# A change to a kernel

A Trainium2 kernel in raw Bass. Each change is traced through the code before it is run; then its result is given, and at the end why.

## The inputs

From the reference program:

~~~python
kernel_name = 'mk_gnn_ffn_d4_gnn_r16_d9afd5'
~~~

The reference program's inputs, by name, type and shape:

~~~text
x: float32 [625, 512]
src: int32 [20000]
dst: int32 [20000]
edge_type_32: int32 [20000]
edge_weight: float32 [20000]
edge_weight1: float32 [20000, 1]
L0_gnn_weight: float32 [8, 512, 512]
L0_gnn_bias: float32 [512]
L0_ffn_Wg: float32 [512, 16]
L0_ffn_bg: float32 [16]
L0_ffn_We: float32 [16, 512, 512]
L0_ffn_be: float32 [16, 512]
L1_gnn_W_conv: float32 [512, 128]
L1_gnn_b_conv: float32 [128]
L1_gnn_W_lin: float32 [128, 512]
L1_gnn_b_lin: float32 [512]
L1_ffn_gate_weight: float32 [1, 512, 8]
L1_ffn_experts: float32 [8, 512, 512]
L2_gnn_bases: float32 [8, 512, 512]
L2_gnn_w_comp: float32 [32, 8]
L2_gnn_h_bias: float32 [512]
L2_ffn_W_ih: float32 [4, 2048, 512]
L2_ffn_W_hh: float32 [4, 2048, 512]
L2_ffn_b_ih: float32 [4, 2048]
L2_ffn_b_hh: float32 [4, 2048]
L2_ffn_W_sel: float32 [4, 1536]
L2_ffn_b_sel: float32 [4]
L3_gnn_W1: float32 [512, 1024]
L3_gnn_att_src1: float32 [4, 256]
L3_gnn_att_dst1: float32 [4, 256]
L3_gnn_b1: float32 [1024]
L3_gnn_W2: float32 [1024, 1024]
L3_gnn_att_src2: float32 [4, 256]
L3_gnn_att_dst2: float32 [4, 256]
L3_gnn_b2: float32 [1024]
L3_gnn_fcW: float32 [1024, 512]
L3_gnn_fcb: float32 [512]
L3_ffn_r_w1: float32 [512, 128]
L3_ffn_r_b1: float32 [128]
L3_ffn_r_w2: float32 [128, 3]
L3_ffn_r_b2: float32 [3]
L3_ffn_wq0: float32 [512, 512]
L3_ffn_wk0: float32 [512, 512]
L3_ffn_wv0: float32 [512, 512]
L3_ffn_wo0: float32 [512, 512]
L3_ffn_wq1: float32 [512, 512]
L3_ffn_wk1: float32 [512, 256]
L3_ffn_wv1: float32 [512, 256]
L3_ffn_wo1: float32 [512, 512]
L3_ffn_wq2: float32 [512, 512]
L3_ffn_wk2: float32 [512, 64]
L3_ffn_wv2: float32 [512, 64]
L3_ffn_wo2: float32 [512, 512]
~~~

## The kernel

This version passes the check below. Parts that the changes do not touch are left out, as marked.

~~~python
from contextlib import ExitStack
import concourse.bass as bass
from concourse import mybir
from concourse.alu_op_type import AluOpType as ALU
F32 = mybir.dt.float32
F16 = mybir.dt.float16
BF16 = mybir.dt.bfloat16
U32 = mybir.dt.uint32
I32 = mybir.dt.int32
ACT = mybir.ActivationFunctionType
X_AXIS = mybir.AxisListType.X
RMAX = bass.bass_isa.ReduceOp.absmax
N = 625
D = 512
R = 125
NT = N // R
# ... lines 17 to 24 left out
def allocate(nc, ctx, I):
    B = Buffers()
    B.I = I
    def sb(name, shape, dt):
        return ctx.enter_context(nc.sbuf_tensor(name, shape, dt))
    def sem(name):
        return ctx.enter_context(nc.semaphore(name))
    B.x = sb("x", [R, NT, D], F32)
    B.xn_full = sb("xn", [128, NT * D], F32)
    B.xn = B.xn_full[0:R, :].rearrange("p (j d) -> p j d", j=NT)
    B.xnT = sb("xnT", [128, KC * N], F32)
    B.ident = sb("ident", [128, 128], F32)
    B.iota_h = sb("iota_h", [R, N], F16)
    B.iota_f = sb("iota_f", [R, N], F32)
    B.ones = sb("ones", [128, 128], F32)
    B.zero = sb("zero", [128, 512], BF16)
    B.srci = sb("srci", [R, ET], I32)
    B.w = sb("w", [R, ET], F32)
    B.srcf = sb("srcf", [R, ET], F32)
    B.dstf = sb("dstf", [R, ET], F32)
    B.cnt = sb("cnt", [R, NT, N], F32)
    B.wdeg = sb("wdeg", [R, NT], F32)
    B.stats = sb("ln_stats_sb", [R, NT, 6], F32)
    B.mv = sb("ln_mv", [R, NT, 2], F32)
    B.var = sb("ln_var_sb", [R, NT], F32)
# ... lines 50 to 57 stand in the diff
    I = B.I
    with ExitStack() as ctx:
# ... lines 60 to 64 left out
            sp.dma_start(B.ident[:], I["c_ident"]).then_inc(loaded, 16)
            sp.wait_ge(loaded, 32)
# ... lines 67 to 73 stand in the diff
                           allow_small_or_imprecise_dtypes=True)
            nc.gpsimd.iota(B.iota_h[:], [[1, N]], base=0, channel_multiplier=0,
                           allow_small_or_imprecise_dtypes=True)
def inverse_root(nc, dve, out, v, root, step, base):
    nc.vector.reciprocal(out, root).then_inc(step, 1)
    dve.wait_ge(step, base + 1)
    nc.vector.tensor_tensor(root, out, out, ALU.mult).then_inc(step, 1)
    dve.wait_ge(step, base + 2)
    nc.vector.scalar_tensor_tensor(out=root, in0=root, scalar=-0.5, in1=v, op0=ALU.mult,
                                   op1=ALU.mult).then_inc(step, 1)
    dve.wait_ge(step, base + 3)
# ... lines 85 to 90 stand in the diff
    B.ln_calls += 1
# ... lines 92 to 102 stand in the diff
            inverse_root(nc, dve, B.rstd[:], B.var[:], B.root[:], B.ln_rstd, 4 * call)
            for j in range(NT):
                nc.vector.tensor_scalar(B.xn[:, j, :], B.x[:, j, :], B.mv[:, j, 0:1], B.rstd[:, j:j + 1],
                                        ALU.subtract, ALU.mult).then_inc(B.ln_norm, 1)
        @block.tensor
        def _(pe):
            for j in range(NT):
                pe.wait_ge(B.ln_norm, base + j + 1)
# ... lines 111 to 113 left out
                t.then_inc(B.ln_turn, 1)
        @block.scalar
        def _(act):
            act.wait_ge(B.ln_var, call + 1)
            nc.scalar.activation(B.root[:], B.var[:], ACT.Sqrt).then_inc(B.ln_sqrt, 1)
            for j in range(NT):
                act.wait_ge(B.ln_turn, base + j + 1)
                nc.scalar.copy(B.xnT[:].rearrange("p (c n) -> p c n", c=KC)[:, :, j * R:(j + 1) * R],
                               B.bank[j][:, 0:KC * R].rearrange("p (c n) -> p c n", c=KC)).then_inc(B.ln_xnT, 1)
def count_edges(nc, ctx, B):
    I = B.I
    def sb(name, shape, dt):
        return here.enter_context(nc.sbuf_tensor(name, shape, dt))
    def sem(name):
        return nc.alloc_semaphore(name)
    (loaded, cast, wsplit, hot_ready, hot_used, wcols, done) = [
        sem("cnt_" + n) for n in "loaded cast wsplit hot_ready hot_used wcols done".split()]
    evac = sem("cnt_evac")
    S = N + 3
    TAIL = S - 512
    with ExitStack() as here:
# ... lines 135 to 143 left out
        def _(sp):
            for dst, name in ((B.srci, "src"), (dsti, "dst"), (B.w, "edge_weight")):
# ... lines 146 to 151 stand in the diff
            nc.vector.tensor_copy(w3[:, :, 0], B.w[:]).then_inc(wsplit, 1)
            dve.wait_ge(wsplit, 1)
# ... lines 154 to 160 left out
            def hots(k, b):
# ... lines 162 to 165 left out
                nc.vector.tensor_copy(hot_s[:, b, N:S], w3[:, bass.ds(k, 1), :]).then_inc(hot_ready, 1)
# ... lines 167 to 174 left out
            for m in range(NT):
                nc.vector.tensor_copy(B.cnt[:, m, 0:512], B.bank[m][0:R, :]).then_inc(evac, 1)
                nc.vector.tensor_copy(B.cnt[:, m, 512:N], tail(m)[:, 0:N - 512]).then_inc(evac, 1)
                nc.vector.tensor_reduce(B.wdeg[:, m:m + 1], tail(m)[:, N - 512:TAIL], X_AXIS, ALU.add).then_inc(evac, 1)
        @block.tensor
        def _(pe):
            for i in range(7):
                nc.tensor.matmul(B.bank[i][0:R, :], B.zero[0:R, 0:R], B.zero[0:R, :], start=True, stop=False)
            def add(k, b):
# ... lines 184 to 195 left out
def chebyshev(nc, ctx, B):
    I = B.I
    K = I["L0_gnn_weight"].shape[0]
    def sb(name, shape, dt):
        return here.enter_context(nc.sbuf_tensor(name, shape, dt))
    def sem(name):
        return nc.alloc_semaphore(name)
    (w_loaded0, w_loaded1, bias_loaded, deg_done, dinv_step, row_done, lap_step, xw_done, prod_done, b_ready,
     half_ready, w_used, fin, root_done, rsqrt_step) = [sem("cheb_" + n) for n in (
# ... lines 205 to 208 left out
    with ExitStack() as here:
# ... lines 210 to 217 left out
        bk = sb("cheb_b", [R, 3, NT, D], F32)
# ... lines 219 to 221 left out
        def _(sp):
            sp.dma_start(bias[:], I["L0_gnn_bias"].rearrange("(a d) -> a d", a=1)).then_inc(bias_loaded, 16)
# ... lines 224 to 229 left out
        def _(dve):
# ... lines 231 to 254 left out
            for k in reversed(range(K)):
                for m in range(NT):
# ... lines 257 to 259 left out
                    if k == 0:
                        nc.vector.tensor_tensor(bk[:, 0, m, :], p, bk[:, 2, m, :], ALU.subtract).then_inc(fin, 1)
                    elif k >= K - 2:
                        nc.vector.tensor_copy(bk[:, k % 3, m, :], p).then_inc(b_ready, 1)
                    else:
                        dve.wait_ge(b_ready, NT * (K - 1 - k) + m)
                        nc.vector.tensor_tensor(bk[:, k % 3, m, :], p, bk[:, (k + 2) % 3, m, :],
                                                ALU.subtract).then_inc(b_ready, 1)
                if k == 1:
                    for m in range(NT):
                        dve.wait_ge(b_ready, NT * (K - 2) + m + 1)
                        nc.vector.tensor_scalar(half[:, m, :], bk[:, 1, m, :], 0.5, None,
# ... lines 272 to 278 stand in the diff
            nc.scalar.activation(root[:], deg[:], ACT.Sqrt).then_inc(root_done, 1)
        @block.tensor
        def _(pe):
# ... lines 282 to 291 left out
            pe.wait_ge(bias_loaded, 16)
# ... lines 293 to 322 left out
def route_expert(nc, ctx, B):
    I = B.I
    EX = I["L0_ffn_Wg"].shape[1]
    def sb(name, shape, dt):
        return here.enter_context(nc.sbuf_tensor(name, shape, dt))
    def sem(name):
        return nc.alloc_semaphore(name)
    (g_loaded, e_loaded, mean_ready, logit_done, top_step, exp_done, picked, gate_ready, gate_wide, gate_kept,
     prod_done) = [sem("route_" + n) for n in (
# ... lines 332 to 334 left out
    with ExitStack() as here:
# ... lines 336 to 348 left out
        pick = sb("route_pick", [1, 8], U32)
# ... lines 350 to 353 left out
        def _(sp):
            sp.dma_start(wg[:], I["L0_ffn_Wg"].rearrange("(c p) e -> p c e", p=128)).then_inc(g_loaded, 16)
            sp.dma_start(bg[:], I["L0_ffn_bg"].rearrange("(a e) -> a e", a=1)).then_inc(g_loaded, 16)
            sp.wait_ge(picked, 1)
# ... lines 358 to 360 left out
            sp.dma_start(be[:], I["L0_ffn_be"][bass.ds(e, 1), :]).then_inc(e_loaded, 16)
        @block.vector
        def _(dve):
            nc.vector.tensor_reduce(total[:], xnT, X_AXIS, ALU.add).then_inc(top_step, 1)
# ... lines 365 to 367 left out
            nc.vector.tensor_copy(logit[:], B.bank[0][0:1, 0:EX]).then_inc(top_step, 1)
# ... lines 369 to 376 left out
            nc.vector.max_index(pick[:], best[:], score[:]).then_inc(picked, 1)
# ... lines 378 to 380 left out
            dve.wait_ge(gate_kept, 1)
# ... lines 382 to 388 stand in the diff
            nc.scalar.activation(score[:], logit[:], ACT.Exp, bias=neg_top[:], accum_out=total_e[:]
                                 ).then_inc(exp_done, 1)
        @block.tensor
        def _(pe):
            pe.wait_ge(g_loaded, 32)
            pe.wait_ge(mean_ready, 1)
            o = B.bank[0][0:1, 0:EX]
# ... lines 396 to 410 left out
SLOTS = 16
LOT = 4
AHEAD = 2
def gcn(nc, ctx, B):
    I = B.I
    H = I["L1_gnn_W_conv"].shape[1]
    def sb(name, shape, dt):
        return here.enter_context(nc.sbuf_tensor(name, shape, dt))
    def sem(name):
        return nc.alloc_semaphore(name)
    (loaded, deg_step, root_done, rsqrt_step, h_done, h_scaled, h_stored, idx_kept, hot_ready,
     hot_used, agg_done, agg_kept, bias_ready, bias_done, out_done) = [sem("gcn_" + n) for n in (
         "loaded deg_step root_done rsqrt_step h_done h_scaled h_stored idx_kept hot_ready "
         "hot_used agg_done agg_kept bias_ready bias_done out_done").split()]
    gathered = [sem(f"gcn_gathered{i}") for i in range(SLOTS)]
    idx_ready = [sem(f"gcn_idx_ready{i}") for i in range(SLOTS // LOT)]
    h_dram = nc.dram_tensor("gcn_h_rows", (N, H), F32, kind="Internal").ap()
    xnT = B.xnT[:].rearrange("p (c n) -> p c n", c=KC)
    with ExitStack() as here:
# ... lines 430 to 441 left out
        rows = sb("gcn_rows", [R, SLOTS, H], F32)
# ... lines 443 to 466 left out
        def _(dve):
            nc.vector.memset(idx_all[:, ET:ET + AHEAD * LOT], 0).then_inc(idx_kept, 1)
            nc.vector.tensor_copy(idx_all[:, 0:ET], B.srci[:]).then_inc(idx_kept, 1)
            nc.vector.tensor_scalar(deg[:], B.wdeg[:], 1.0, None, ALU.add).then_inc(deg_step, 1)
# ... lines 471 to 481 left out
            def hots(k, b):
                nc.vector.tensor_scalar(hot[:, b, :], B.iota_f[:], B.dstf[:, bass.ds(k, 1)],
                                        B.w[:, bass.ds(k, 1)], ALU.is_equal, ALU.mult).then_inc(hot_ready, 1)
# ... lines 485 to 488 left out
            with dve.Fori(0, ET // SLOTS) as g:
                for i in range(SLOTS):
                    k = g * SLOTS + i
                    dve.wait_ge(hot_used, k + 1)
                    if i % LOT == 0:
                        at = (i + AHEAD * LOT) % SLOTS
                        nc.vector.tensor_copy(idx[:, at:at + LOT], idx_all[:, bass.ds(k + AHEAD * LOT, LOT)]
                                              ).then_inc(idx_ready[at // LOT], 1)
# ... lines 497 to 501 left out
            for m in range(NT):
                dve.wait_ge(out_done, m + 1)
                nc.vector.scalar_tensor_tensor(out=B.x[:, m, :], in0=B.bank[2 + m][0:R, :],
                                               scalar=dinv[:, m:m + 1], in1=B.x[:, m, :], op0=ALU.mult,
                                               op1=ALU.add).then_inc(deg_step, 1)
# ... lines 507 to 513 stand in the diff
            nc.scalar.activation(root[:], deg[:], ACT.Sqrt).then_inc(root_done, 1)
        @block.tensor
# ... lines 516 to 549 left out
def choose_experts(nc, ctx, B):
    I = B.I
    EX = I["L1_ffn_experts"].shape[0]
    ROUNDS = -(-(N // EX) // 8)
    SPARE = 8 * ROUNDS - N // EX
    def sb(name, shape, dt):
        return here.enter_context(nc.sbuf_tensor(name, shape, dt))
    def sem(name):
        return nc.alloc_semaphore(name)
    (g_loaded, w_loaded0, w_loaded1, logit_done, step, sum_done, gates_ready, gatesT_done, pick_step, taken_ready,
     taken_done, prod_done, added) = [sem("choose_" + n) for n in (
# ... lines 561 to 564 left out
    with ExitStack() as here:
# ... lines 566 to 594 left out
        def _(dve):
# ... lines 596 to 599 left out
            for it in range(SINKHORN_ITERS):
                dve.wait_ge(sum_done, it + 1)
                nc.vector.tensor_reduce(by_e[:], B.bank[6][0:R, 0:NT * EX].rearrange("p (j e) -> p e j", j=NT),
                                        X_AXIS, ALU.add).then_inc(step, 1)
# ... lines 604 to 608 left out
                nc.vector.tensor_reduce(by_n[:], gates[:], X_AXIS, ALU.add).then_inc(step, 1)
# ... lines 610 to 616 left out
            nc.vector.tensor_copy(left[:, 0:500], B.bank[0][0:EX, 0:500]).then_inc(pick_step, 1)
            nc.vector.tensor_copy(left[:, 500:N], B.bank[1][0:EX, 0:R]).then_inc(pick_step, 1)
# ... lines 619 to 630 left out
            nc.vector.tensor_tensor(order[:], took[:], over_n(B.iota_f[:, 1:EX + 1]), ALU.mult).then_inc(pick_step, 1)
# ... lines 632 to 636 left out
            nc.vector.tensor_tensor(coef[:], coef[:], took[:], ALU.mult).then_inc(pick_step, 1)
            dve.wait_ge(pick_step, n + 5)
# ... lines 639 to 644 stand in the diff
                    if e > 0:
# ... lines 646 to 652 stand in the diff
            for m in range(NT):
                for c in range(KC):
                    last = nc.tensor.matmul(B.bank[5][0:R, m * EX:(m + 1) * EX], xnT[:, c, m * R:(m + 1) * R],
                                            wg[:, c, :], start=(c == 0), stop=(c == KC - 1))
            last.then_inc(logit_done, 1)
            for it in range(SINKHORN_ITERS):
                pe.wait_ge(gates_ready, it + 1)
                nc.tensor.matmul(B.bank[6][0:R, 0:NT * EX], B.ones[0:R, 0:R],
# ... lines 661 to 672 left out
            for e in range(EX):
                pe.wait_ge(w_loaded[e % 2], 16 * (e // 2 + 1))
                for m in range(NT):
                    i = e * NT + m
                    if i >= 8:
                        pe.wait_ge(added, i - 7)
# ... lines 679 to 688 left out
        B.largest = largest
# ... lines 690 to 695 left out
def relational_rows(nc, ctx, B):
# ... lines 697 to 704 left out
    def sb(name, shape, dt):
        return here.enter_context(nc.sbuf_tensor(name, shape, dt))
    def sem(name):
        return nc.alloc_semaphore(name)
    (comp_loaded, mix_ready, filled, kept_v, kept_a, last_stored, base_looked) = [sem("rel_" + n) for n in (
        "comp_loaded mix_ready filled kept_v kept_a last_stored base_looked").split()]
    w_loaded = [sem(f"rel_w_loaded{b}") for b in range(NB)]
    z_loaded = [sem(f"rel_z_loaded{m}") for m in range(NT)]
    z_stored = [sem(f"rel_z_stored{i}") for i in range(4)]
    h_stored = [sem(f"rel_h_stored{i}") for i in range(3)]
    z_dram = nc.dram_tensor("rel_z", (NG + 1, NB, GROUP, D), F32, kind="Internal").ap()
    B.rel_h = nc.dram_tensor("rel_h", (N * NR, D), F32, kind="Internal").ap()
# ... lines 717 to 887 left out
BUFS = 4
def relational_sum(nc, ctx, B):
# ... lines 890 to 892 left out
    def sb(name, shape, dt):
        return here.enter_context(nc.sbuf_tensor(name, shape, dt))
    def sem(name):
        return nc.alloc_semaphore(name)
# ... lines 897 to 902 left out
    with ExitStack() as here:
# ... lines 904 to 909 left out
        rows = sb("sum_rows", [R, SLOTS, D], F32)
        parts = sb("sum_parts", [R, BUFS, 2, D], F16)
# ... lines 912 to 939 left out
        def _(dve):
# ... lines 941 to 944 left out
            nc.vector.scalar_tensor_tensor(out=idxf[:], in0=B.srcf[:], scalar=float(NR), in1=idxf[:],
                                           op0=ALU.mult, op1=ALU.add).then_inc(idx_step, 1)
# ... lines 947 to 969 left out
            nc.vector.tensor_scalar(code[:, 0:1], expo[:], -1.0, 268.0, ALU.mult, ALU.add).then_inc(scale_step, 1)
            nc.vector.tensor_scalar(code[:, 1:2], expo[:], -14.0, None, ALU.add).then_inc(scale_step, 1)
# ... lines 972 to 976 left out
            with dve.Fori(0, ET // SLOTS) as g:
                for i in range(SLOTS):
                    k = dve.snap(g * SLOTS + i)
                    dve.wait_ge(used, k + 1)
                    if i % LOT == 0:
                        at = (i + AHEAD * LOT) % SLOTS
                        nc.vector.tensor_copy(idx[:, at:at + LOT], idx_all[:, bass.ds(k + AHEAD * LOT, LOT)]
                                              ).then_inc(idx_ready[at // LOT], 1)
# ... lines 985 to 987 left out
                    nc.vector.scalar_tensor_tensor(out=parts[:, i % BUFS, 1, :], in0=rows[:, i, :],
                                                   scalar=norm[:, bass.ds(k, 1)], in1=parts[:, i % BUFS, 0, :],
                                                   op0=ALU.mult, op1=ALU.subtract).then_inc(lo_ready, 1)
            dve.wait_ge(bias_done, 1)
            for m in range(NT):
                nc.vector.tensor_tensor(B.x[:, m, :], B.x[:, m, :], B.bank[NT][0:R, :], ALU.add
                                        ).then_inc(scale_step, 1)
            for m in range(NT):
# ... lines 996 to 1002 stand in the diff
            with act.Fori(0, ET // SLOTS) as g:
                for i in range(SLOTS):
# ... lines 1005 to 1010 left out
                    nc.scalar.activation(parts[:, i % BUFS, 0, :], rows[:, i, :], ACT.Copy,
                                         scale=norm[:, bass.ds(k, 1)]).then_inc(hi_ready, 1)
        @block.tensor
        def _(pe):
# ... lines 1015 to 1020 left out
            with pe.Fori(0, ET // SLOTS) as g:
                for i in range(SLOTS):
                    pe.wait_ge(lo_ready, g * SLOTS + i + 1)
                    pe.wait_ge(hot_ready, g * SLOTS + i + 1)
                    for m in range(NT):
                        for a in range(2):
                            last = nc.tensor.matmul(B.bank[m][0:R, :], hot[:, i % BUFS, m * R:(m + 1) * R],
                                                    parts[:, i % BUFS, a, :], start=False, stop=False)
                    last.then_inc(used, 1)
            for m in range(NT):
                nc.tensor.matmul(B.bank[m][0:R, :], B.zero[0:R, 0:R], B.zero[0:R, :], start=False, stop=True
                                 ).then_inc(done, 1)
STEPS = N
CELLS = 4
GC = D // 128 * 4
GATES = 4
# ... lines 1037 to 1043 stand in the diff
FIRST_MAX = 10
SCALE_TILE = 43
# ... lines 1046 to 1051 left out
        def sb(name, shape, dt):
            return here.enter_context(nc.sbuf_tensor("lstm_" + name, shape, dt))
# ... lines 1054 to 1063 left out
def lstm_inputs(nc, ctx, B, L):
    I = B.I
    def sb(name, shape, dt):
        return here.enter_context(nc.sbuf_tensor("xg_" + name, shape, dt))
    def sem(name):
        return nc.alloc_semaphore("xg_" + name)
    (b_loaded, w_bias, bias_step, bias_stored, counts_kept, done, hi_ready, rest_ready, mid_ready, lo_ready, lx_done,
     lx_kept, lx_stored, max_step, max_all, scale_step, scale_ready, high_ready, low_ready) = [sem(n) for n in (
         "b_loaded w_bias bias_step bias_stored counts_kept done hi_ready rest_ready mid_ready lo_ready lx_done "
         "lx_kept lx_stored max_step max_all scale_step scale_ready high_ready low_ready").split()]
    w_loaded = [sem(f"w_loaded{i}") for i in range(2)]
    piece_loaded = [sem(f"piece_loaded{i}") for i in range(PIECES)]
    stored = [sem(f"stored{i}") for i in range(4)]
    GROUPS = GATES * 4
    TILES = GROUPS * NT
    PER = BLOCKS // PIECES
    B.xg = nc.dram_tensor("lstm_xg", (GROUPS, STEPS, 3, 512), BF16, kind="Internal").ap()
    B.bias = nc.dram_tensor("lstm_bias", (GROUPS, 3, 512), BF16, kind="Internal").ap()
    B.lx = nc.dram_tensor("lstm_lx", (STEPS, CELLS), F32, kind="Internal").ap()
    B.cnt_kept = nc.dram_tensor("lstm_cnt", (R, NT, N), F32, kind="Internal").ap()
    xnT = B.xnT[:].rearrange("p (c n) -> p c n", c=KC)
    parts = B.cnt[:].rearrange("p j n -> p (j n)").bitcast(BF16)[:, 0:4 * 3 * 512].rearrange(
# ... lines 1086 to 1091 left out
    with ExitStack() as here:
# ... lines 1093 to 1206 left out
        def _(act):
            def keep_hi(i):
# ... lines 1209 to 1213 left out
                nc.scalar.copy(parts[:, i % 4, 0], B.bank[i % 6][0:R, :]).then_inc(hi_ready, 1)
            def keep_mid(i):
                act.wait_ge(rest_ready, i + 1)
                nc.scalar.copy(parts[:, i % 4, 1], rest[:, i % 2]).then_inc(mid_ready, 1)
# ... lines 1218 to 1252 left out
def lstm_steps(nc, ctx, B, L):
    I = B.I
    def sb(name, shape, dt):
# ... lines 1256 to 1265 stand in the diff
    part_f = (0, B.bank[0], done_f, summed_f)
    part_g = (1, B.bank[1], done_g, summed_g)
    part_i = (2, B.bank[2], done_i, summed_i)
    part_o = (3, B.bank[3], done_o, summed_o)
    parts = (part_f, part_g, part_i, part_o)
    score = B.bank[4][0:1, 0:8]
# ... lines 1272 to 1279 stand in the diff
        top = sb("top", [1, 8], F32)
        pick = sb("pick", [1, 8], U32)
        summed = sb("summed", [128, GC], F32)
        act_out = sb("act_out", [128, GC], F32)
        tc = sb("tc", [128, 4], F32)
        h_weight = sb("h_weight", [128, CELLS, KC], F32)
# ... lines 1286 to 1304 stand in the diff
            sp.dma_start(B.cnt[:], B.cnt_kept).then_inc(counts_back, 16)
            sp.wait_ge(counts_back, 16)
# ... lines 1307 to 1313 stand in the diff
            def keep(t, n):
                pool.wait_ge(h_ready, n)
                nc.gpsimd.tensor_copy(L.h[:, bass.ds(t * 4, 4)], state[:, 4:8]).then_inc(h_kept, 1)
            keep(0, 1)
            with pool.Fori(1, STEPS) as t:
# ... lines 1319 to 1327 stand in the diff
                act.wait_ge(summed_g, n)
                nc.scalar.activation(act_out[:, 4:8], summed[:, 4:8], ACT.Tanh, scale=L.inv[:, 0:1]
                                     ).then_inc(tanh_g, 1)
                act.wait_ge(summed_i, n)
                nc.scalar.activation(act_out[:, 8:12], summed[:, 8:12], ACT.Sigmoid, scale=L.inv[:, 0:1]
                                     ).then_inc(sig_i, 1)
# ... lines 1334 to 1354 stand in the diff
                    last = nc.tensor.matmul(bank[32 * q:32 * q + 32, 128 * s:128 * s + 128], h_parts[:, c, :],
                                            w[:, s, c, q, a, 128 * p:128 * p + 128], start=False, stop=stop,
                                            tile_position=(0, 32 * q))
# ... lines 1358 to 1376 stand in the diff
                pe.sem_inc(input_score_ready, -1)
                nc.tensor.matmul(score[:, 0:CELLS], B.ones[0:1, 0:1], input_score[:], start=True, stop=False)
                pe.wait_ge(c_ready, t)
                for k in range(KC):
                    nc.tensor.matmul(score[:, 0:CELLS], state[:, k:k + 1], L.wsel[:, :, k], start=False, stop=False)
                pe.wait_ge(h_weight_ready, t)
                pe.wait_ge(tc_ready, t)
                for k in range(KC):
                    last = nc.tensor.matmul(score[:, 0:CELLS], tc[:, k:k + 1], h_weight[:, :, k], start=False,
                                            stop=(k == KC - 1))
# ... lines 1387 to 1395 stand in the diff
                    with pe.If(s < 1):
                        cell(0)
                    with pe.Else():
                        cell(1)
                with pe.Else():
                    with pe.If(s < 3):
                        cell(2)
# ... lines 1403 to 1416 stand in the diff
        @block.vector
        def _(dve):
            def add_rows(part, s, n):
                p, bank, done, summed_part = part
                nc.vector.tensor_reduce(summed[:, 4 * p:4 * p + 4], bank[:, bass.ds(s * 128, 128)].rearrange(
                    "p (b r) -> p b r", r=32), X_AXIS, ALU.add, apply_transpose=True
# ... lines 1423 to 1429 left out
            def new_c(n):
                dve.wait_ge(ig_ready, n)
                nc.vector.tensor_tensor(state[:, 0:4], fc[:], ig[:], ALU.add).then_inc(c_ready, 1)
            def weigh_h(n):
                dve.wait_ge(sig_o, n)
                nc.vector.tensor_tensor(h_weight[:], L.wsel[:, :, 4:8], act_out[:, 12:16].rearrange(
                    "p (a k) -> p a k", a=1).to_broadcast((128, CELLS, KC)), ALU.mult).then_inc(h_weight_ready, 1)
# ... lines 1437 to 1442 left out
            def new_h_lo(n):
# ... lines 1444 to 1454 stand in the diff
                dve.wait_ge(top_ready, 1)
# ... lines 1456 to 1474 stand in the diff
                if t is not None:
# ... lines 1476 to 1478 left out
            nc.vector.memset(xg[:], 0.0).then_inc(cleared, 1)
            nc.vector.memset(score, -3e38)
            nc.vector.memset(state[:], 0.0)
            nc.vector.memset(h_parts[:], 0.0).then_inc(init, 1)
            dve.wait_ge(init, 1)
            dve.wait_ge(rows_loaded, 16)
            nc.vector.tensor_scalar(rows[:], rows_f[:], L.up[:, 0:1], None, ALU.mult).then_inc(rows_ready, 1)
# ... lines 1486 to 1491 left out
def add_hidden(nc, ctx, B, L):
    turned = nc.alloc_semaphore("hidden_turned")
    h = L.h[:].rearrange("p (t c) -> p t c", c=KC)
    with nc.Block() as block:
# ... lines 1496 to 1503 left out
        def _(dve):
            for m in range(NT):
# ... lines 1506 to 1514 stand in the diff
def graph_attention(nc, ctx, B):
    I = B.I
    with ExitStack() as here:
        def sb(name, shape, dt):
            return here.enter_context(nc.sbuf_tensor(name, shape, dt))
# ... lines 1520 to 1532 left out
def add_self_loops(nc, ctx, B, G):
    loaded, looped = [nc.alloc_semaphore("loops_" + n) for n in ("loaded", "looped")]
    with nc.Block() as block:
# ... lines 1536 to 1540 left out
        def _(dve):
            for m in range(NT):
                d = B.cnt[:, m, m * R:(m + 1) * R]
                nc.vector.tensor_tensor(d, d, B.ident[0:R, 0:R], ALU.add).then_inc(looped, 1)
# ... lines 1545 to 1547 left out
def gat_layer(nc, ctx, B, G, layer, inT, kc):
    I = B.I
    def sb(name, shape, dt):
        return here.enter_context(nc.sbuf_tensor(f"gat{layer}_" + name, shape, dt))
    def sem(name):
        return nc.alloc_semaphore(f"gat{layer}_" + name)
    (w_loaded, v_loaded, h_done, h_kept, step, a_ready, aT_done, aT_ready, row_done, e_ready, leaked, masked, top_ready,
     exp_ready, p_ready, p_turned, pT_kept_a, pT_kept_v, out_done, scaled, kept) = [sem(n) for n in (
         "w_loaded v_loaded h_done h_kept step a_ready aT_done aT_ready row_done e_ready leaked masked top_ready "
         "exp_ready p_ready p_turned pT_kept_a pT_kept_v out_done scaled kept").split()]
    with ExitStack() as here:
# ... lines 1559 to 1577 left out
        def row(hd):
            return B.bank[2 * (hd % 2)][0:R, 0:500], B.bank[2 * (hd % 2) + 1][0:R, 0:R]
        @block.sync
        def _(sp):
            sp.dma_start(w[:], I[f"L3_gnn_W{layer}"].rearrange("(c p) n -> p c n", p=128)).then_inc(w_loaded, 16)
            for i, name in enumerate(("src", "dst")):
                sp.dma_start(att[:, i, :], I[f"L3_gnn_att_{name}{layer}"].rearrange("(a h) d -> a (h d)", a=1)
                             .to_broadcast((R, HH))).then_inc(v_loaded, 16)
# ... lines 1586 to 1686 left out
        def _(dve):
# ... lines 1688 to 1724 left out
            def finish(i):
# ... lines 1726 to 1735 left out
                nc.vector.scalar_tensor_tensor(out=res[:, i % 2, :], in0=B.bank[6 + i % 2][0:R, 0:HID],
                                               scalar=inv[:, s], in1=bias[:, hd * HID:(hd + 1) * HID],
                                               op0=ALU.mult, op1=ALU.add).then_inc(scaled, 1)
# ... lines 1739 to 1758 left out
def gat_turn(nc, ctx, B, G, layer):
# ... lines 1760 to 1762 left out
    with nc.Block() as block:
# ... lines 1764 to 1775 left out
        def _(act):
            for c in range(C):
                act.wait_ge(turned, c + 1)
                nc.scalar.copy(G.outT[:, c, 0:500], B.bank[2 * (c % 4)][:, 0:500]).then_inc(kept_a, 1)
# ... lines 1780 to 1784 left out
def gat_head(nc, ctx, B, G):
# ... lines 1786 to 1788 left out
    with ExitStack() as here:
# ... lines 1790 to 1805 left out
        @block.vector
# ... lines 1807 to 1813 stand in the diff
def routed_attention(nc, ctx, B):
    I = B.I
    NK = len(KV)
    def sb(name, shape, dt):
        return here.enter_context(nc.sbuf_tensor("att_" + name, shape, dt))
    def sem(name):
        return nc.alloc_semaphore("att_" + name)
    (r_loaded, mean_step, hidden_done, hidden_ready, logit_done, pick_step, exp_done, picked, wq_loaded, wk_loaded,
     wv_loaded, wo_loaded, k_done, k_kept, k_tail_kept, q_done, q_kept, v_done, v_kept, s_done, max_step, max_ready, exp_ready,
     p_turned, pT_kept_a, pT_kept_v, o_done, inv_ready, o_kept, o_turned, oT_kept, out_done, added,
     out_stored) = [sem(n) for n in (
# ... lines 1825 to 1840 left out
    with ExitStack() as here:
# ... lines 1842 to 1853 left out
        pick = sb("pick", [1, 8], U32)
# ... lines 1855 to 1870 left out
        def _(sp):
# ... lines 1872 to 1875 left out
            sp.wait_ge(picked, 1)
# ... lines 1877 to 1996 left out
        def _(pe):
# ... lines 1998 to 2067 left out
            def turn_out(m):
# ... lines 2069 to 2071 left out
                elif m >= 1:
                    pe.wait_ge(added, m)
# ... lines 2074 to 2112 left out
        B = allocate(nc, ctx, I)
        B.out_rows = out.rearrange("(j p) d -> p j d", p=R)
# ... lines 2115 to 2121 left out
def lay_out(inputs):
# ... lines 2123 to 2125 left out
    out["c_w_compT"] = np.ascontiguousarray(out.pop("L2_gnn_w_comp").T)
    out["c_same16"] = np.tile(np.eye(16, dtype=np.float32), (8, 1))
    out["c_sel4"] = np.kron(np.eye(4, dtype=np.float32), np.ones((1, 125), np.float32))
    order = [1, 2, 0, 3]
    w = out.pop("L2_ffn_W_ih").reshape(4, 4, 4, 4, 32, 4, 128)[:, order]
    out["c_w_ih"] = np.ascontiguousarray(w.transpose(1, 2, 6, 5, 0, 3, 4).reshape(16, 128, 4, 512))
    w = out.pop("L2_ffn_W_hh").reshape(4, 4, 4, 4, 32, 4, 4, 32)[:, order]
    out["c_w_hh"] = np.ascontiguousarray(w.transpose(0, 5, 7, 6, 2, 1, 3, 4).reshape(4, 128, 16, 512))
# ... lines 2134 to 2143 stand in the diff
        out["c_w" + name] = np.stack([np.repeat(w.reshape(512, -1, 64), 512 // w.shape[1], 1).reshape(512, 512) for w in ws])
    w = out.pop("L2_ffn_W_sel")
    h, c = (w[:, i * 512:(i + 1) * 512].reshape(4, 4, 4, 32).transpose(1, 3, 0, 2).reshape(128, 4, 4)
            for i in range(2))
    out["c_w_sel_state"] = np.ascontiguousarray(np.concatenate([c, h], 2))
    out["c_w_sel_x"] = np.ascontiguousarray(w[:, 1024:].reshape(4, 4, 128).transpose(2, 1, 0))
# ... lines 2150 to 2164 left out
~~~

## The check

Each version is built for the chip and then run in the instruction-level simulator with its race detector on. The run must end, and the outputs must be finite and agree with the reference within bounds. A version can fail by a data race, a semaphore race, a deadlock, NaN or inf, wrong values, a read of memory that it has not written, or a refusal by the build. The simulator fills memory that was never written with NaN and refuses most reads of bytes that still belong to an earlier tile.

## Change 1, to the kernel above

~~~diff
--- before.py
+++ after.py
@@ -50,8 +50,8 @@
     B.root = sb("ln_root", [R, NT], F32)
     B.rstd = sb("ln_rstd_sb", [R, NT], F32)
     B.bank = [ctx.enter_context(nc.psum_tensor(f"bank{i}", [128, 512], F32)) for i in range(8)]
-    B.ln_stats, B.ln_aggr, B.ln_rstd, B.ln_norm, B.ln_turn, B.ln_xnT, B.ln_var, B.ln_sqrt = [
-        sem(n) for n in ("ln_stats", "ln_aggr", "ln_rstd", "ln_norm", "ln_turn", "ln_xnT", "ln_var", "ln_sqrt")]
+    B.x_ready, B.ln_stats, B.ln_aggr, B.ln_rstd, B.ln_norm, B.ln_turn, B.ln_xnT, B.ln_var, B.ln_sqrt = [
+        sem(n) for n in ("x_ready", "ln_stats", "ln_aggr", "ln_rstd", "ln_norm", "ln_turn", "ln_xnT", "ln_var", "ln_sqrt")]
     B.ln_calls = 0
     return B
 def load_constants(nc, B):
@@ -67,7 +67,7 @@
         @block.vector
         def _(dve):
             nc.vector.memset(B.ones[:], 1.0)
-            nc.vector.memset(B.zero[:], 0.0)
+            nc.vector.memset(B.zero[:], 0.0).then_inc(B.x_ready, NT)
         @block.gpsimd
         def _(pool):
             nc.gpsimd.iota(B.iota_f[:], [[1, N]], base=0, channel_multiplier=0,
@@ -85,6 +85,13 @@
     nc.vector.scalar_tensor_tensor(out=out, in0=root, scalar=1.5, in1=out, op0=ALU.add,
                                    op1=ALU.mult).then_inc(step, 1)
     dve.wait_ge(step, base + 4)
+def take_stats(nc, dve, B, m):
+    base = NT * B.ln_calls
+    dve.wait_ge(B.x_ready, base + m + 1)
+    nc.vector.bn_stats(B.stats[:, m, :], B.x[:, m, :]).then_inc(B.ln_stats, 1)
+    if m > 0:
+        dve.wait_ge(B.ln_stats, base + m)
+        nc.vector.bn_aggr(B.mv[:, m - 1, :], B.stats[:, m - 1, :]).then_inc(B.ln_aggr, 1)
 def layernorm(nc, B):
     base = NT * B.ln_calls
     call = B.ln_calls
@@ -92,11 +99,8 @@
     with nc.Block() as block:
         @block.vector
         def _(dve):
-            for j in range(NT):
-                nc.vector.bn_stats(B.stats[:, j, :], B.x[:, j, :]).then_inc(B.ln_stats, 1)
-            for j in range(NT):
-                dve.wait_ge(B.ln_stats, base + j + 1)
-                nc.vector.bn_aggr(B.mv[:, j, :], B.stats[:, j, :]).then_inc(B.ln_aggr, 1)
+            dve.wait_ge(B.ln_stats, base + NT)
+            nc.vector.bn_aggr(B.mv[:, NT - 1, :], B.stats[:, NT - 1, :]).then_inc(B.ln_aggr, 1)
             dve.wait_ge(B.ln_aggr, base + NT)
             nc.vector.tensor_scalar(B.var[:], B.mv[:, :, 1], EPS, None, ALU.add).then_inc(B.ln_var, 1)
             dve.wait_ge(B.ln_sqrt, call + 1)
@@ -146,6 +150,8 @@
                 sp.dma_start(dst[:], I[name].rearrange("(p k) -> p k", p=R)).then_inc(loaded, 16)
         @block.vector
         def _(dve):
+            for m in range(NT):
+                take_stats(nc, dve, B, m)
             dve.wait_ge(loaded, 48)
             nc.vector.tensor_copy(B.srcf[:], B.srci[:]).then_inc(cast, 1)
             nc.vector.tensor_copy(B.dstf[:], dsti[:]).then_inc(cast, 1)
@@ -272,7 +278,10 @@
                                                 ALU.mult).then_inc(half_ready, 1)
             for m in range(NT):
                 dve.wait_ge(fin, m + 1)
-                nc.vector.tensor_tensor(B.x[:, m, :], B.x[:, m, :], bk[:, 0, m, :], ALU.add).then_inc(fin, 1)
+                nc.vector.tensor_tensor(B.x[:, m, :], B.x[:, m, :], bk[:, 0, m, :], ALU.add).then_inc(B.x_ready, 1)
+                if m > 0:
+                    take_stats(nc, dve, B, m - 1)
+            take_stats(nc, dve, B, NT - 1)
         @block.scalar
         def _(act):
             act.wait_ge(dinv_step, 3)
@@ -382,7 +391,10 @@
             for m in range(NT):
                 dve.wait_ge(prod_done, m + 1)
                 nc.vector.scalar_tensor_tensor(out=B.x[:, m, :], in0=B.bank[m][0:R, :], scalar=gates[:, 0:1],
-                                               in1=B.x[:, m, :], op0=ALU.mult, op1=ALU.add)
+                                               in1=B.x[:, m, :], op0=ALU.mult, op1=ALU.add).then_inc(B.x_ready, 1)
+                if m > 0:
+                    take_stats(nc, dve, B, m - 1)
+            take_stats(nc, dve, B, NT - 1)
         @block.scalar
         def _(act):
             act.wait_ge(top_step, 4)
@@ -507,7 +519,10 @@
             dve.wait_ge(bias_done, 1)
             dve.wait_ge(deg_step, 4 + NT)
             for m in range(NT):
-                nc.vector.tensor_tensor(B.x[:, m, :], B.x[:, m, :], B.bank[7][0:R, :], ALU.add)
+                nc.vector.tensor_tensor(B.x[:, m, :], B.x[:, m, :], B.bank[7][0:R, :], ALU.add).then_inc(B.x_ready, 1)
+                if m > 0:
+                    take_stats(nc, dve, B, m - 1)
+            take_stats(nc, dve, B, NT - 1)
         @block.scalar
         def _(act):
             act.wait_ge(deg_step, 3)
@@ -639,6 +654,7 @@
             nc.vector.tensor_tensor(coef[:], coef[:], gates[:], ALU.mult).then_inc(pick_step, 1)
             dve.wait_ge(pick_step, n + 6)
             for e in range(EX):
+                x_step = B.x_ready if e == EX - 1 else added
                 for m in range(NT):
                     i = e * NT + m
                     dve.wait_ge(prod_done, i + 1)
@@ -646,7 +662,10 @@
                         dve.wait_ge(added, i - NT + 1)
                     nc.vector.scalar_tensor_tensor(out=B.x[:, m, :], in0=B.bank[i % 8][0:R, :],
                                                    scalar=coef[:, m, e:e + 1], in1=B.x[:, m, :],
-                                                   op0=ALU.mult, op1=ALU.add).then_inc(added, 1)
+                                                   op0=ALU.mult, op1=ALU.add).then_inc(x_step, 1)
+                    if e == EX - 1 and m > 0:
+                        take_stats(nc, dve, B, m - 1)
+            take_stats(nc, dve, B, NT - 1)
         @block.tensor
         def _(pe):
             pe.wait_ge(g_loaded, 16)
@@ -996,7 +1015,10 @@
                 dve.wait_ge(scale_step, 8 + m)
                 dve.wait_ge(done, m + 1)
                 nc.vector.scalar_tensor_tensor(out=B.x[:, m, :], in0=B.bank[m][0:R, :], scalar=inv, in1=B.x[:, m, :],
-                                               op0=ALU.mult, op1=ALU.add)
+                                               op0=ALU.mult, op1=ALU.add).then_inc(B.x_ready, 1)
+                if m > 0:
+                    take_stats(nc, dve, B, m - 1)
+            take_stats(nc, dve, B, NT - 1)
         @block.scalar
         def _(act):
             act.wait_ge(norm_ready, 1)
@@ -1037,7 +1059,8 @@
 XG_CHUNK = 5
 XG_SLOTS = 3
 XG_RING = XG_SLOTS * XG_CHUNK
-XG_ROWS = GATES * 4 * 3
+XG_ROWS = 4 * 3
+AHEAD_HALVES = 3
 BLOCKS = CELLS * KC * 4
 SHIFT = 2
 PIECES = 16
@@ -1256,10 +1279,10 @@
         return here.enter_context(nc.sbuf_tensor("step_" + name, shape, dt))
     def sem(name):
         return nc.alloc_semaphore("step_" + name)
-    (lx_loaded, counts_back, init, cleared, rows_loaded, rows_ready, bias_loaded, xg_loaded, injected, input_score_ready, score_done, top_ready, picked,
+    (lx_loaded, counts_back, init, cleared, row_ready, rows_loaded, rows_ready, bias_loaded, xg_loaded, injected, input_score_ready, score_done, top_ready, picked,
      done_f, done_g, done_i, done_o, summed_f, summed_g, summed_i, summed_o, sig_f, sig_i, tanh_g, sig_o, fc_ready,
      ig_ready, c_ready, tc_ready, h_weight_ready, h_ready, h_hi_ready, h_lo_ready, h_kept) = [sem(n) for n in (
-         "lx_loaded counts_back init cleared rows_loaded rows_ready bias_loaded xg_loaded injected input_score_ready score_done top_ready picked "
+         "lx_loaded counts_back init cleared row_ready rows_loaded rows_ready bias_loaded xg_loaded injected input_score_ready score_done top_ready picked "
          "done_f done_g done_i done_o summed_f summed_g summed_i summed_o sig_f sig_i tanh_g sig_o fc_ready "
          "ig_ready c_ready tc_ready h_weight_ready h_ready h_hi_ready h_lo_ready h_kept").split()]
     w = L.raw[:, 0:BLOCKS, :].bitcast(F16).rearrange("p (s c q) (a k) -> p s c q a k", s=CELLS, c=KC, a=2)
@@ -1272,8 +1295,9 @@
     halves = [(c, a) for c in range(KC) for a in range(2)]
     with ExitStack() as here:
         xg = sb("xg", [128, XG_RING, 512], BF16)
-        rows_f = sb("rows_f", [128, GATES, 128], F32)
-        rows = sb("rows", [128, GATES, 128], BF16)
+        row = sb("row", [128, 512], BF16)
+        rows_f = sb("rows_f", [128, 128], F32)
+        rows = sb("rows", [128, 128], BF16)
         state = sb("state", [128, 8], F32)
         h_parts = sb("h_parts", [128, KC, 32], F16)
         input_score = sb("input_score", [1, CELLS], F32)
@@ -1286,19 +1310,24 @@
         fc = sb("fc", [128, 4], F32)
         ig = sb("ig", [128, 4], F32)
         block = here.enter_context(nc.Block())
-        XG_DONE = 3 * 16
+        XG_DONE = GATES * 3 * 16
         bias_rows = B.bias.rearrange("n a (t g) -> (n a) t g", t=1)
         @block.sync
         def _(sp):
             def load(k, slot):
-                for a in range(3):
-                    sp.dma_start(xg[16 * a:16 * a + 16, bass.ds(slot * XG_CHUNK, XG_CHUNK), :],
-                                 B.xg[:, bass.ds(k * XG_CHUNK, XG_CHUNK), a, :]).then_inc(xg_loaded, 16)
+                for p in range(GATES):
+                    for a in range(3):
+                        at = 32 * p + 4 * a
+                        sp.dma_start(xg[at:at + 4, bass.ds(slot * XG_CHUNK, XG_CHUNK), :],
+                                     B.xg[4 * p:4 * p + 4, bass.ds(k * XG_CHUNK, XG_CHUNK), a, :]).then_inc(xg_loaded, 16)
             sp.dma_start(rows_f[:], I["c_xg_rows"]).then_inc(rows_loaded, 16)
             sp.dma_start(L.lx, B.lx.rearrange("(a t) s -> a (t s)", a=1)).then_inc(lx_loaded, 16)
             sp.wait_ge(cleared, 1)
-            sp.dma_start(xg[64:64 + XG_ROWS, :, :], bias_rows.to_broadcast((XG_ROWS, XG_RING, 512))
-                         ).then_inc(bias_loaded, 16)
+            for p in range(GATES):
+                at = 32 * p + XG_ROWS
+                sp.dma_start(xg[at:at + XG_ROWS, :, :],
+                             bias_rows[p * XG_ROWS:(p + 1) * XG_ROWS].to_broadcast((XG_ROWS, XG_RING, 512))
+                             ).then_inc(bias_loaded, 16)
             for slot in range(XG_SLOTS):
                 load(slot, slot)
                 sp.wait_ge(xg_loaded, XG_DONE * (slot + 1))
@@ -1307,7 +1336,7 @@
             with sp.Fori(XG_SLOTS, STEPS // XG_CHUNK) as k:
                 sp.wait_ge(init, 1)
                 sp.wait_ge(xg_loaded, k * XG_DONE)
-                sp.wait_ge(injected, (k - (XG_SLOTS - 1)) * XG_CHUNK - 1)
+                sp.wait_ge(row_ready, (k - (XG_SLOTS - 1)) * XG_CHUNK)
                 load(k, k % XG_SLOTS)
         @block.gpsimd
         def _(pool):
@@ -1319,9 +1348,7 @@
                 keep(t, t + 1)
         @block.scalar
         def _(act):
-            def activate(n, ahead=True, last=False):
-                if ahead and not last:
-                    act.wait_ge(xg_loaded, ((n + 1) // XG_CHUNK + 1) * XG_DONE)
+            def activate(n, first=False, ahead=True, last=False):
                 act.wait_ge(summed_f, n)
                 nc.scalar.activation(act_out[:, 0:4], summed[:, 0:4], ACT.Sigmoid, scale=L.inv[:, 0:1]
                                      ).then_inc(sig_f, 1)
@@ -1334,21 +1361,34 @@
                 if ahead:
                     nc.scalar.copy(input_score[:], L.lx[:, bass.ds(n * CELLS, CELLS)]).then_inc(input_score_ready, 1)
                 act.wait_ge(summed_o, n)
+                if first:
+                    nc.scalar.copy(row[:], xg[:, 1, :]).then_inc(row_ready, 1)
                 nc.scalar.activation(act_out[:, 12:16], summed[:, 12:16], ACT.Sigmoid, scale=L.inv[:, 0:1]
                                      ).then_inc(sig_o, 1)
                 act.wait_ge(c_ready, n)
                 nc.scalar.activation(tc[:], state[:, 0:4], ACT.Tanh).then_inc(tc_ready, 1)
+                if ahead and not last:
+                    act.wait_ge(xg_loaded, ((n + 1) // XG_CHUNK + 1) * XG_DONE)
+                    act.wait_ge(injected, n)
+                    nc.scalar.copy(row[:], xg[:, next_row(n), :].rearrange("p t k -> p (t k)")).then_inc(row_ready, 1)
+            def next_row(n):
+                return bass.ds((n + 1) % XG_RING, 1)
+            act.wait_ge(bias_loaded, 16 * GATES)
+            act.wait_ge(xg_loaded, XG_DONE)
+            nc.scalar.copy(row[:], xg[:, 0, :]).then_inc(row_ready, 1)
             act.wait_ge(lx_loaded, 16)
-            activate(1)
+            activate(1, first=True)
             with act.Fori(1, STEPS - 2) as t:
                 activate(act.snap(t + 1))
             activate(STEPS - 1, last=True)
             activate(STEPS, ahead=False)
         @block.tensor
         def _(pe):
-            def inject(part, at, stop):
+            def inject(part, stop):
                 p, bank, _, _ = part
-                return nc.tensor.matmul(bank[:], rows[:, p, :], xg[:, at, :], start=True, stop=stop)
+                held = slice(32 * p, 32 * p + 2 * XG_ROWS)
+                return nc.tensor.matmul(bank[:], rows[held, :], row[held, :], start=True, stop=stop,
+                                        tile_position=(32 * p, 0))
             def add_half(part, s, c, a, stop):
                 p, bank, _, _ = part
                 for q in range(4):
@@ -1358,19 +1398,14 @@
                 return last
             def cell(s):
                 for part in parts:
-                    for c, a in halves[2 if part is part_f else 0:]:
+                    for c, a in halves[AHEAD_HALVES if part is part_f else 0:]:
                         last = add_half(part, s, c, a, stop=(c == KC - 1 and a == 1))
                     last.then_inc(part[2], 1)
-            def inject_f_g(t):
-                at = bass.ds(t % XG_RING, 1)
-                for part in (part_f, part_g):
+            def inject_all(t):
+                pe.wait_ge(row_ready, t + 1)
+                for part in parts:
                     pe.wait_ge(part[3], t)
-                    inject(part, at, stop=False)
-            def inject_i_o(t):
-                at = bass.ds(t % XG_RING, 1)
-                for part in (part_i, part_o):
-                    pe.wait_ge(part[3], t)
-                    last = inject(part, at, stop=False)
+                    last = inject(part, stop=False)
                 last.then_inc(injected, 1)
             def step(t, ahead=True):
                 pe.wait_ge(input_score_ready, 1)
@@ -1387,9 +1422,8 @@
                 last.then_inc(score_done, 1)
                 pe.wait_ge(h_lo_ready, t)
                 for s in range(CELLS):
-                    for a in range(2):
-                        add_half(part_f, s, 0, a, stop=False)
-                inject_i_o(t)
+                    for c, a in halves[0:AHEAD_HALVES]:
+                        add_half(part_f, s, c, a, stop=False)
                 pe.wait_ge(picked, 1)
                 s = pe.value_load(pick[0:1, 0:1])
                 with pe.If(s < 2):
@@ -1403,14 +1437,13 @@
                     with pe.Else():
                         cell(3)
                 if ahead:
-                    inject_f_g(t + 1)
+                    inject_all(t + 1)
             pe.wait_ge(init, 1)
             pe.wait_ge(rows_ready, 1)
-            pe.wait_ge(bias_loaded, 16)
-            pe.wait_ge(xg_loaded, XG_DONE)
+            pe.wait_ge(row_ready, 1)
             for part in parts:
-                inject(part, slice(0, 1), stop=True).then_inc(part[2], 1)
-            inject_f_g(1)
+                inject(part, stop=True).then_inc(part[2], 1)
+            inject_all(1)
             with pe.Fori(1, STEPS - 1) as t:
                 step(t)
             step(STEPS - 1, ahead=False)
@@ -1444,11 +1477,6 @@
                 dve.wait_ge(h_hi_ready, n)
                 nc.vector.tensor_tensor(h_parts[:, :, 1], state[:, 4:8], h_parts[:, :, 0], ALU.subtract
                                         ).then_inc(h_lo_ready, 1)
-            def parts_taken():
-                dve.sem_inc(done_f, -1)
-                dve.sem_inc(done_g, -1)
-                dve.sem_inc(done_i, -1)
-                dve.sem_inc(done_o, -1)
             def choose():
                 dve.wait_ge(score_done, 1)
                 nc.vector.max(top[:], score).then_inc(top_ready, 1)
@@ -1456,19 +1484,23 @@
                 nc.vector.max_index(pick[:], top[:], score).then_inc(picked, 1)
             def chosen():
                 dve.wait_ge(picked, 1)
-                s = dve.value_load(pick[0:1, 0:1], min_val=0, max_val=CELLS - 1)
-                dve.sem_inc(score_done, -1)
-                dve.sem_inc(top_ready, -1)
-                parts_taken()
-                return s
+                return dve.value_load(pick[0:1, 0:1], min_val=0, max_val=CELLS - 1)
             def finish(s, t, n):
                 add_rows(part_f, s, n)
+                dve.sem_inc(done_f, -1)
                 if t is not None:
                     dve.sem_inc(picked, -1)
                 add_rows(part_g, s, n)
+                dve.sem_inc(done_g, -1)
+                if t is not None:
+                    dve.sem_inc(score_done, -1)
                 forget(n)
                 add_rows(part_i, s, n)
+                dve.sem_inc(done_i, -1)
+                if t is not None:
+                    dve.sem_inc(top_ready, -1)
                 add_rows(part_o, s, n)
+                dve.sem_inc(done_o, -1)
                 new_i(n)
                 new_c(n)
                 weigh_h(n)
@@ -1506,9 +1538,13 @@
                 dve.wait_ge(turned, m + 1)
                 for c in range(KC):
                     x = B.x[:, m, :].rearrange("p (q c r) -> p q c r", q=4, c=KC)[:, :, c, :]
-                    nc.vector.scalar_tensor_tensor(
+                    last = nc.vector.scalar_tensor_tensor(
                         out=x, in0=B.bank[m][0:R, c * 128:(c + 1) * 128].rearrange("p (q r) -> p q r", q=4),
                         scalar=1.0 / H_SCALE, in1=x, op0=ALU.mult, op1=ALU.add)
+                last.then_inc(B.x_ready, 1)
+                if m > 0:
+                    take_stats(nc, dve, B, m - 1)
+            take_stats(nc, dve, B, NT - 1)
 HEADS = 4
 HID = 256
 HH = HEADS * HID
@@ -1807,7 +1843,10 @@
         def _(dve):
             for m in range(NT):
                 dve.wait_ge(done, m + 1)
-                nc.vector.tensor_tensor(B.x[:, m, :], B.x[:, m, :], B.bank[m][0:R, :], ALU.add)
+                nc.vector.tensor_tensor(B.x[:, m, :], B.x[:, m, :], B.bank[m][0:R, :], ALU.add).then_inc(B.x_ready, 1)
+                if m > 0:
+                    take_stats(nc, dve, B, m - 1)
+            take_stats(nc, dve, B, NT - 1)
 AH = 8
 DK = D // AH
 KV = (8, 4, 1)
@@ -2134,10 +2173,11 @@
     for name in ("b_ih", "b_hh"):
         b = out.pop("L2_ffn_" + name).reshape(4, 4, 4, 4, 32)[:, order]
         out["c_" + name] = np.ascontiguousarray(b.transpose(1, 2, 0, 3, 4).reshape(16, 512))
-    rows = np.zeros((128, 4, 128), np.float32)
+    rows = np.zeros((128, 128), np.float32)
     for n in range(16):
-        rows[n:48:16, n // 4, 32 * (n % 4)] = 1.0
-        rows[64 + 3 * n:64 + 3 * n + 3, n // 4, 32 * (n % 4)] = 1.0
+        p, j = n // 4, n % 4
+        rows[32 * p + j:32 * p + 12:4, 32 * j] = 1.0
+        rows[32 * p + 12 + 3 * j:32 * p + 15 + 3 * j, 32 * j] = 1.0
     out["c_xg_rows"] = rows
     for name in "qkvo":
         ws = [out.pop(f"L3_ffn_w{name}{i}") for i in range(3)]
~~~

### Trace

1. Hunks in order.
- `allocate`: semaphore `x_ready`.
- `load_constants`: the `B.zero` memset gives `x_ready` +NT (5).
- `take_stats`: `bn_stats` for tile m, `bn_aggr` for tile m-1; `layernorm` keeps only the last `bn_aggr`.
- `count_edges`: `take_stats` calls; `chebyshev`, `route_expert`, `gcn`, `choose_experts`, `relational_sum`, `add_hidden`, `gat_head`: `x_ready` increments and `take_stats` calls. Chebyshev's `fin` and choose's last-expert `added` increments move to `x_ready`.
- LSTM: `xg` layout by gate (32 partitions each), new `row` [128,512] BF16, smaller `rows`/`rows_f`, `XG_DONE` 48 to 192, `bias_loaded` 16 to 64, new `row_ready`.
- ACT copies rows. PE injects four gates with K=24 at `tile_position=(32*p, 0)`. `AHEAD_HALVES` is 3.
- DVE: `parts_taken` removed, decrements moved into `finish`.
- `lay_out`: `c_xg_rows` (128,128).

2. Layernorm counts. Call 0 has base 0. The memset sets `x_ready` to 5, so waits 1..5 pass. `bn_stats` raises `ln_stats` 1..5. For m=1, `dve.wait_ge(B.ln_stats, base + m)` is 1, then `bn_aggr` of tile 0; four aggregations give `ln_aggr`=4. `layernorm` waits `ln_stats` 5, adds the fifth, and waits `ln_aggr` 5. Call 1 has base 5: chebyshev's x adds raise `x_ready` 6..10 and the waits are 6..10. Eight producers printed give calls 0 to 7, ending at 40. Whether `count_edges` is called ahead of the first `layernorm` is in left-out lines; the counts fit only that order, and nothing printed contradicts it.

3. Is x loaded when `count_edges` reads it? The memset's +5 says nothing of the DMA, but SP has `sp.wait_ge(loaded, 32)` inside the `load_constants` block, and the old layernorm also read x with no wait of its own, after that block. The new reader is in a later block as well. The Trainium skill does not say how a block ends, so this rests on the block construct, not on `x_ready`.

4. Are `mv` and `stats` overwritten while still read? The readers of `mv`, and of the last tile of `stats`, are DVE instructions of the previous `layernorm` block (the other tiles of `stats` are read before it, by the `bn_aggr` in `take_stats`): the normalise reads `mv` and increments `ln_norm`, which PE waits for through all five tiles. PE's transposes then feed ACT's `xnT`, which the sublayer consumes. The producers of x come after that use, so the new `bn_aggr` cannot precede the old normalise.

5. `choose_experts`. `added` now stops at (EX-1)*5. The largest DVE wait is i-4 at i=5*EX-1, which is 5*EX-5, exactly the total. PE's largest printed wait is i-7 = 5*EX-8, below it. With e=EX-1, `x_ready` rises per tile and `take_stats(m-1)` follows. Closed by `dve.wait_ge(added, i - NT + 1)`. In chebyshev, the printed `fin` waits are m+1 ≤ 5, still met by the five k==0 increments.

6. `add_hidden`: four writes to one tile, only the fourth increments. Could `bn_stats` see an earlier piece unfinished? The Trainium skill's VectorE and PSUM pages give DVE as a strict FIFO, with a DVE op starting after the pipe empties, and the wait is on the last op's completion. The other three are done by then.

7. LSTM layout. For p=3, a=2: `at`=104, rows 104..107 from groups 12..15. Bias starts at 108: 12 rows, ordered 3*j+a. `rows[32*p+j:32*p+12:4, 32*j]` selects 96+j, 100+j, 104+j; `rows[32*p+12+3*j:32*p+15+3*j, 32*j]` selects the three bias rows. All agree, and output partition 32*j is as before. `held` is 24 partitions, 96..119 at most. Partitions 24..31 of each group are read by ACT's full copy, but the `xg` memset wrote them: `cleared`, then SP's bias DMA, then `bias_loaded`.

8. Matmul legality. lhsT is [24,128], rhs [24,512], both BF16 starting at 32*p; output is one whole bank from partition 0. By the Trainium skill's TensorE page the row of a tile position follows the operands' start at 0/32/64/96 and the column follows the output's start, so (96,0) agrees. Different row tiles of one tiling mode may not write one bank and quadrant together; here p writes bank p, so the four injects have four banks. Later additions to a bank use all 128 rows, so they share every row group and cannot be a disjoint tile beside the inject. `start=True` covers all 512 columns and all quadrants, and later halves add.

9. `row` handoff, first trips. ACT waits `bias_loaded` 64 and `xg_loaded` 192, copies row 0: `row_ready`=1. PE injects four times, one `done_*` each. ACT in `activate(1, first=True)` waits `summed_o` 1, which follows `done_o`, after all four injects; it copies row 1: 2. PE `inject_all(1)` waits 2 and summed 1, `injected`=1. ACT waits `injected` 1, copies row 2: 3. PE `step(1)` ends in `inject_all(2)`, waiting 3 and summed 2. ACT `activate(2)` waits `injected` 2, met by that inject. No cycle: `inject_all(n)` needs only the row from `activate(n-1)` and sums of n, whose needs precede ACT's tail wait.

10. `row` last trips. `Fori(1, 623)` gives n=2..623, so the last copy is row 624 and `row_ready`=625. PE's last is `inject_all(624)`, waiting 625. `activate(624, last=True)` and 625 copy none. Matmuls complete in program order, so `injected` on the fourth covers the earlier three.

11. Ring. k=3 reuses slot 0: SP waits `row_ready` 5, meaning row 4 was copied. For k=124 it waits 610, row 609, the last of chunk 121, the occupant of slot 1. ACT reading row 624 waits 125*192=24000. Can twelve DMAs on one semaphore fake a count? SP waits `k * XG_DONE` before issuing chunk k, so each threshold is the full sum of all issued. Row 1 lies in chunk 0.

12. Decrements. Previously `chosen` lowered last step's `done_*`. Now `sem_inc(done_f, -1)` follows that step's `add_rows`. Where `done` is waited for is in left-out lines of `add_rows`. Could the decrement pass that wait? The old `dve.sem_inc(picked, -1)` stands at the same place and needs the wait to have passed, as PE must have read `picked`; that shows dependence on it, not proof. Counts: initial inject 1, reduce, 0; each step 1 then 0. PE's next increment is behind the next `picked`, after the decrement in DVE order. `score_done` falls before `weigh_h`, whose `h_weight_ready` the next score needs. `top_ready` is DVE's own.

13. Halves. For the f gate PE adds (0,0),(0,1),(1,0) ahead for every cell after `h_lo_ready`, and `cell` starts f at `halves[3:]`: none lost or doubled. `inject_all` waits each `part[3]`, so no bank is overwritten while DVE reads it.

14. Space in the LSTM falls: +1024 for `row`, -1536 and -768 bytes for `rows_f` and `rows`.

15. No fault found. The riskiest new access is ACT overwriting `row` while PE may read it, closed by `act.wait_ge(injected, n)`. The remaining doubt is the unseen wait of step 12 and the call order of step 2. The forecast is a pass.

Verdict before the run: it passes the check (chance of passing: 83 in 100).

### Result

The version passed the check. It also gave the right result on a Trainium2 chip.

## Why change 1 passed

A near version deadlocked:

~~~text
DeadlockException: Deadlock detected!
simulate(): machine quiescent with 9 timeline(s) still parked — deadlock:
  Core 0: ACT waits for DVE, DVE waits for ACT.
  The program has branches, so an instruction said to be still to come may never run.
  Core 0: ACT is stuck at I-6886 (TensorCopy, kernel.py:1378): step_summed_o (Sem172) is 0 and must be >= 1. DVE I-8107 (TensorReduce, kernel.py:1454) would add 1, but comes 3 instructions after I-8104, where DVE is stuck; 2 more instructions would add to it.
[cut]
~~~

From that version to this one:

~~~diff
--- before.py
+++ after.py
@@ -1349,5 +1349,5 @@
         @block.scalar
         def _(act):
-            def activate(n, ahead=True, last=False):
+            def activate(n, first=False, ahead=True, last=False):
                 act.wait_ge(summed_f, n)
                 nc.scalar.activation(act_out[:, 0:4], summed[:, 0:4], ACT.Sigmoid, scale=L.inv[:, 0:1]
@@ -1362,4 +1362,6 @@
                     nc.scalar.copy(input_score[:], L.lx[:, bass.ds(n * CELLS, CELLS)]).then_inc(input_score_ready, 1)
                 act.wait_ge(summed_o, n)
+                if first:
+                    nc.scalar.copy(row[:], xg[:, 1, :]).then_inc(row_ready, 1)
                 nc.scalar.activation(act_out[:, 12:16], summed[:, 12:16], ACT.Sigmoid, scale=L.inv[:, 0:1]
                                      ).then_inc(sig_o, 1)
@@ -1375,8 +1377,6 @@
             act.wait_ge(xg_loaded, XG_DONE)
             nc.scalar.copy(row[:], xg[:, 0, :]).then_inc(row_ready, 1)
-            act.wait_ge(summed_o, 1)
-            nc.scalar.copy(row[:], xg[:, 1, :]).then_inc(row_ready, 1)
             act.wait_ge(lx_loaded, 16)
-            activate(1)
+            activate(1, first=True)
             with act.Fori(1, STEPS - 2) as t:
                 activate(act.snap(t + 1))
~~~

The riskiest place is the start of the LSTM loop, where `row` is refilled with row 1 after the first four injects. Those raise the `done_*` semaphores, not `injected`, so ACT uses `act.wait_ge(summed_o, n)` to know that PE has finished with row 0.

The near version put `act.wait_ge(summed_o, 1)` and that copy before `activate(1)`. The message has ACT stuck at I-6886, a TensorCopy, with `step_summed_o` at 0, while DVE's I-8107 (TensorReduce) would raise it but comes 3 instructions after I-8104, where DVE is stuck. `finish` runs `add_rows` for f and g, then `forget(n)`, then i and o. Likely DVE was in `forget(n)`, waiting for `sig_f`: the message does not name that semaphore, and the body of `forget` is not printed. ACT raises `sig_f` only inside `activate(1)`, behind the stuck copy.

Here `if first:` places the copy inside `activate`, after the f, g and i activations and the existing `summed_o` wait. DVE therefore gets what it needs to reach the o reduction, and the copy still follows all four injects. `inject_all(1)` then meets `row_ready` 2. The deciding rule comes from the code and the message: an in-order engine must not wait for a result that needs its own later instruction.

The trace in hindsight. No step's conclusion proves false here. Step 9 decided it: its walk of the first trips, recounted, gives `row_ready` 1, 2, 3 and `injected` 1 before the refill with row 2. It did not say why the row 1 copy must sit behind the f activation, which is what the near version shows; step 15 named the steady-state refill, guarded by `injected`, as riskiest instead. Step 9's "No cycle" says that `inject_all(n)` needs only the row from `activate(n-1)`, which is false for n=1: row 1 is copied in `activate(1)` itself. That "No cycle" also rested on the unprinted body of `forget`, which step 9 did not mention. Step 6 left out the exception on the VectorE page of the Trainium skill, that a next op that is not held starts earlier; what holds there is the in-order queue and the wait on the last write's completion. Step 2 rested on the left-out call order, step 3 on the block construct, and step 12 on the unseen wait in `add_rows`; the pass is consistent with all three, and the chip gave the right result.

To carry over. When a wait and a copy are added to an in-order engine's start-up, check that the awaited increment does not depend, through another engine, on instructions placed later on that same engine.
